# A change to a kernel

A Trainium2 kernel in Tile. Each change is traced through the code before it is run; then its result is given, and at the end why.

## The inputs

From the reference program:

~~~python
kernel_name = 'mk_adj_preln_d4_adj_256_4adb9f'
~~~

The reference program's inputs, by name, type and shape:

~~~text
x: float32 [128, 64, 256]
adj: float32 [64, 64]
L0_gnn_W1: float32 [512, 256]
L0_gnn_b1: float32 [512]
L0_gnn_g1: float32 [512]
L0_gnn_be1: float32 [512]
L0_gnn_W2: float32 [256, 512]
L0_gnn_b2: float32 [256]
L0_gnn_g2: float32 [256]
L0_gnn_be2: float32 [256]
L1_gnn_W1: float32 [256, 128]
L1_gnn_b1: float32 [128]
L1_gnn_W2: float32 [128, 256]
L1_gnn_b2: float32 [256]
L2_gnn_Wg0: float32 [256, 256]
L2_gnn_bg0: float32 [256]
L2_gnn_Wg1: float32 [256, 256]
L2_gnn_bg1: float32 [256]
L2_gnn_Wih: float32 [4, 1024, 256]
L2_gnn_Whh: float32 [4, 1024, 256]
L2_gnn_bih: float32 [4, 1024]
L2_gnn_bhh: float32 [4, 1024]
L3_gnn_W_lin: float32 [256, 256]
L3_gnn_W_val: float32 [256, 256]
L3_gnn_a: float32 [4, 64]
L3_gnn_W_out: float32 [256, 256]
L3_gnn_src: int32 [512]
L3_gnn_dst: int32 [512]
~~~

## The kernel

This version passes the check below. Parts that the changes do not touch are left out, as marked.

~~~python
from contextlib import ExitStack
import concourse.bass as bass
import concourse.tile as tile
from concourse import mybir
from concourse.masks import make_identity
from concourse._compat import with_exitstack
F32 = mybir.dt.float32
I32 = mybir.dt.int32
AF = mybir.ActivationFunctionType
ALU = mybir.AluOpType
AX = mybir.AxisListType
PSUM = bass.MemoryType.PSUM
# ... lines 13 to 18 left out
class Ops:
# ... lines 20 to 30 left out
    def ts(self, o, a, s1, op0, s2=None, op1=None):
        if op1 is None:
# ... lines 33 to 35 left out
    def stt(self, o, a, s, b, op0, op1, acc=None):
        if acc is None:
# ... lines 38 to 52 left out
class Eig:
    def __init__(self, tc, ctx, k):
        self.tc, self.nc, self.k = tc, tc.nc, k
        self.o = Ops(tc.nc)
        self.pool = ctx.enter_context(tc.tile_pool(name="eig", bufs=1))
        self.ps = ctx.enter_context(tc.tile_pool(name="eigps", bufs=2, space=PSUM))
        self.tiles = {}
# ... lines 60 to 65 left out
    def psum(self, n):
        return self.ps.tile([64, n], F32, name="eps")
# ... lines 68 to 75 left out
    def rsqrt(self, out, name, h):
        o = self.o
        t = self.root2(name, h)
        o.recip(out, t)
        o.ts(out, out, 2.0, ALU.mult)
# ... lines 81 to 99 left out
        self.P = t("P", 1)
# ... lines 101 to 127 left out
    def tridiagonal(self, S):
# ... lines 129 to 134 left out
        E = t("E", 64)
# ... lines 136 to 173 left out
        X = self.mm(ident[:, 62:63].to_broadcast([64, 64]), A)
        o.copy(E[:, 62:63], X[:, 63:64])
        dc = t("dc", 1)
        self.col_of(dc[:], A)
        D = t("D", 64)
        self.row_of(D[:], dc[:])
        return D, E, QT
    def split(self, D, E):
# ... lines 182 to 263 left out
        dc, ec = t("dc", 1), t("ec", 1)
        self.col_of(dc[:], d[:])
        self.col_of(ec[:], ez[:])
        DE = t("DE", 2, 16)
        for x, col in ((0, dc), (1, ec)):
# ... lines 269 to 280 left out
    def leaves_begin(self, DE, n):
# ... lines 282 to 306 left out
        H = t("H", 16, 8)
# ... lines 308 to 313 left out
    def sweep(self):
# ... lines 315 to 356 left out
        M, MR, NM = s16("M"), s16("MR"), s16("NM")
        o.ts(msk[:], J16, ln[:], ALU.is_ge, isq[:], ALU.mult)
        o.stt(M[:], J16, m[:], msk[:], ALU.is_lt, ALU.mult)
        o.ts(x[:], m[:], -1.0, ALU.add)
        o.stt(MR[:], J16, x[:], msk[:], ALU.is_lt, ALU.mult)
        o.ts(NM[:], M[:], -1.0, ALU.mult, 1.0, ALU.add)
# ... lines 363 to 403 left out
        o.cp(S[:, 0:15], M[:, 0:15], H[:, 0:15, 0])
        o.cp(C[:, 0:15], M[:, 0:15], H[:, 0:15, 1])
# ... lines 406 to 428 left out
        self.rsqrt(rn[:], "q_n", h[:])
# ... lines 430 to 450 left out
        o.cp(d[:, 1:16], M[:, 0:15], nd[:, 0:15])
# ... lines 452 to 497 left out
    def merge(self, QT, lam, w, rho, N):
# ... lines 499 to 501 left out
        same = self.SAME[:] if N == 32 else self.ones[:]
        s1 = lambda x: t("m_" + x, 1)
        s64 = lambda x: t("m_" + x, 64)
        DR, lt, eq, P = s64("DR"), s64("lt"), s64("eq"), s64("P")
# ... lines 506 to 514 left out
        X = t("X", N, 4)
# ... lines 516 to 540 left out
        CUR, NP, NN = t("CUR", 4), t("NP", 3), t("NN", 3)
# ... lines 542 to 546 left out
        for j in range(1, N):
            qc, dc, zc = (CUR[:, i:i + 1] for i in range(3))
# ... lines 549 to 551 left out
            o.sub(dt[:], dn, dc)
# ... lines 553 to 567 left out
            o.stt(NP[:, 1:2], dc, c2[:], a[:], ALU.mult, ALU.add)
            o.ts(a[:], dc, s2[:], ALU.mult)
# ... lines 570 to 582 left out
        D, Zr, F = R3[:, 0, :], R3[:, 1, :], R3[:, 2, :]
# ... lines 584 to 668 left out
        self.rsqrt(rr[:], "m_v", xx[:])
# ... lines 670 to 676 left out
    def vectors(self, S, U, UT):
        o, t = self.o, self.t
        D, E, QhT = self.tridiagonal(S)
# ... lines 680 to 686 left out
        o.copy(U, self.mm(GT[:], Z[:])[:])
        o.copy(UT, self.mm(Z[:], GT[:])[:])
GRID = 64
class Ordered:
    def __init__(self, owner, engine):
        self.owner, self.engine, self.last, self.hold = owner, engine, None, None
    def __getattr__(self, name):
        method = getattr(self.engine, name)
        def call(*a, **kw):
            i = method(*a, **kw)
            behind = self.last if self.owner.ordered else self.hold
            if behind is not None:
                self.owner.tc.add_manual_dep(i.ins, behind.ins.name, mybir.DependencyInfo(
                    mybir.DependencyClass.NoSync, mybir.DependencyReason.DATA), reason="issue order")
            if self.hold is None:
# ... lines 702 to 714 left out
        self.at = None
class Plan:
# ... lines 717 to 720 left out
    def place(self, x, at):
        x.at = at
        self.free[x.engine] = at + x.busy
        self.steps.append(x)
        if x.bank is not None:
            self.opened.append(x.bank)
    def start(self, x):
        needs, at = list(x.needs), self.free[x.engine]
        if x.bank is not None and len(self.opened) >= self.banks:
            needs += self.opened[-self.banks]
        for y in needs:
            if y.at is None:
# ... lines 733 to 735 left out
    def fill(self, engine, until):
        while True:
            best = None
            for x in self.queue[engine][:12]:
                at = self.start(x)
                if at is not None and at + x.busy <= until + self.slack[engine] and (best is None or at < best[0]):
                    best = at, x
            if best is None:
# ... lines 744 to 764 left out
class Fast:
    def __init__(self, tc, ctx, k):
        self.tc, self.nc, self.k = tc, k.nc, k
        self.o = Ops(k.nc)
        self.pool = ctx.enter_context(tc.tile_pool(name="fast", bufs=1))
        self.rows = ctx.enter_context(tc.tile_pool(name="fastr", bufs=3))
        self.ps = ctx.enter_context(tc.tile_pool(name="fastps", bufs=2, space=PSUM))
        self.psv = ctx.enter_context(tc.tile_pool(name="fastvps", bufs=1, space=PSUM))
        self.tiles = {}
# ... lines 774 to 777 left out
    def mm(self, *terms, p=64, n=64):
        ps = self.ps.tile([p, n], F32, name="fps")
        for i, (a, b) in enumerate(terms):
            self.nc.tensor.matmul(ps[:], a, b, start=i == 0, stop=i == len(terms) - 1)
        return ps
    def act(self, out, a, f, **kw):
        return self.nc.scalar.activation(out, a, f, **kw)
# ... lines 785 to 795 left out
        self.P = t("P", 64, 1)
# ... lines 797 to 820 left out
        X = self.X0 = t("X0", 128, 64)
# ... lines 822 to 826 left out
    def tridiagonal(self, S, made, plan):
# ... lines 828 to 840 left out
        def keep(name, a, b):
            now[name] = self.mm((a, b))
        d = go("T", lambda: keep("p", S, self.JR[:]), [made], 0.3, 0.5)
        d = go("V", lambda: o.copy(m[:], now["p"][:]), [d], 0.15, 0.28)
        d = go("T", lambda: keep("p", self.JR[:], m[:]), [d], 0.3, 0.5)
        rest = go("V", lambda: o.copy(A[:], now["p"][:]), [d], 0.15, 0.28)
        d = go("T", lambda: keep("p", bc(ident[:64, 63:64]), A[:]), [rest], 0.3, 0.5)
        def first():
            x = now["x"] = self.rows.tile([64, 65], F32, name="f_x", bufs=4)
# ... lines 850 to 857 left out
    def householder(self, c, now, go, row, h, rest, scalars, square):
# ... lines 859 to 866 left out
        def zy():
            now["zp"] = self.ps.tile([64, 64], F32, name="fps")
            nc.tensor.matmul(now["zp"][:, 0:c], bc(ident[0:c, c - 1:c], c), A[0:c, 0:c], start=True, stop=True)
            now["yp"] = self.ps.tile([64, 64], F32, name="fps")
# ... lines 871 to 874 left out
        def row_uk():
            nc.sync.dma_start(V[c:c + 1, 0:c], now["x"][0:1, 0:c])
            now["uk"] = self.rows.tile([64, 64], F32, name="f_uk")
            self.act(now["uk"][:, 0:c], x(0, c), AF.Copy, scale=KAP[:, c:c + 1])
# ... lines 879 to 884 left out
        def outer():
            uk, v = now["uk"], now["v"]
            p = now["p"] = self.ps.tile([64, 64], F32, name="fps")
            nc.tensor.matmul(p[0:c, 0:c], uk[0:1, 0:c], v[0:1, 0:c], start=True, stop=False)
            nc.tensor.matmul(p[0:c, 0:c], v[0:1, 0:c], uk[0:1, 0:c], start=False, stop=True)
        def row_x():
            now["x"] = self.rows.tile([64, 65], F32, name="f_x", bufs=4)
# ... lines 892 to 915 left out
    def reflectors(self):
# ... lines 917 to 919 left out
        p = self.ps.tile([64, 64], F32, name="fps")
# ... lines 921 to 924 left out
        N, NT, B = t("N0", 64, 64), t("NT0", 64, 64), t("B0", 64, 64)
        o.stt(N[:], self.mm((VT[:], VT[:]))[:], kc[:], self.low[:], ALU.mult, ALU.mult)
        p = self.ps.tile([64, 64], F32, name="fps")
        nc.tensor.transpose(p[:], N[:], ident)
        self.act(NT[:], p[:], AF.Copy)
        self.act(B[:], V[:], AF.Copy, scale=kc[:])
# ... lines 931 to 942 left out
    def scale(self):
# ... lines 944 to 952 left out
        D = t("D", 64, 64)
# ... lines 954 to 985 left out
    def poly(self, X, each):
        o, nc, t = self.o, self.nc, self.t
        PB = t("PB", 128, 33, 64)
        W = t("W", 128, 64)
# ... lines 990 to 1000 left out
    def values(self):
# ... lines 1002 to 1026 left out
        p = self.ps.tile([64, 65], F32, name="fps")
# ... lines 1028 to 1052 left out
    def twisted(self):
# ... lines 1054 to 1057 left out
        M, DR = t("M", 128, 64), t("DR", 128, 2, 64)
        o.ts(M[:], self.DD[:], nl[:], ALU.subtract)
        D, R = DR[:, 0, :], DR[:, 1, :]
        o.copy(D[:, 0:1], M[:, 0:1])
        nc.vector.memset(R[:, 63:64], 0.0)
        for s in range(63):
            o.recip(R[:, s:s + 1], D[:, s:s + 1])
            o.ts(D[:, s + 1:s + 2], R[:, s:s + 1], self.E2[:, s + 1:s + 2], ALU.mult, M[:, s + 1:s + 2], ALU.add)
# ... lines 1066 to 1069 left out
        o.sub(g[:], D[0:64, :], M[0:64, :])
# ... lines 1071 to 1133 left out
    def verdict(self, U):
# ... lines 1135 to 1168 left out
        p = self.mm((U, U))
        o.sub(row[:], p[:], self.k.ident[:64, :64])
        o.mul(row[:], row[:], row[:])
        o.red(x[:], row[:], ALU.max)
        o.ts(c[:], x[:], 2e-5 ** 2, ALU.is_le)
        good(c[:])
        bad, li = t("k_bad", 64, 1), t("k_badi", 64, 1, dt=I32)
        o.ts(bad[:], ok[:], 1.0, ALU.not_equal)
        p = self.mm((self.k.ones[:64, 0:64], bad[:]), n=1)
        o.copy(li[:], p[:])
        return li
    def vectors(self, U, UT):
        o, nc, t = self.o, self.nc, self.t
        self.scale()
        self.reflectors()
        self.values()
        self.twisted()
        ZT = t("ZT", 64, 64)
        p = self.ps.tile([64, 64], F32, name="fps")
        nc.tensor.transpose(p[:], self.zs[:], self.k.ident[:64, :64])
        self.act(ZT[:], p[:], AF.Copy)
        o.copy(U, self.mm((self.GT[:], ZT[:]))[:])
        self.act(UT, self.mm((ZT[:], self.GT[:]))[:], AF.Copy)
        return self.verdict(U)
B, N, D = 128, 64, 256
P = 128
NB = 16
TPB = 4
BT = 512
E = 512
HEADS = 4
NG = 4
LN_EPS = 1e-5
BN_EPS = 1e-5
class Ring:
    def __init__(self, places):
        self.places, self.k = places, 0
    def next(self):
        self.k += 1
        return self.places[(self.k - 1) % len(self.places)]
class Kernel:
    def __init__(self, tc, ctx, io):
        self.tc, self.nc, self.ctx, self.io = tc, Engines(tc), ctx, io
        self.o = Ops(self.nc)
        self.const = ctx.enter_context(tc.tile_pool(name="const", bufs=1))
        self.copies = 0
    def c(self, name, *shape, dt=F32):
        return self.const.tile(list(shape), dt, name=name)
    def mm(self, out, lhsT, rhs, start=True, stop=True):
        self.nc.tensor.matmul(out, lhsT, rhs, start=start, stop=stop)
    def act(self, out, a, f, **kw):
        self.nc.scalar.activation(out, a, f, **kw)
    def move(self, out, a):
        self.copies += 1
        if self.copies % 2:
            self.o.copy(out, a)
        else:
            self.act(out, a, AF.Copy)
    def rsqrt(self, pool, out, v, tag):
        o, sh = self.o, list(v.shape)
        y = pool.tile(sh, F32, name=tag + "_y")
        r = pool.tile(sh, F32, name=tag + "_r")
        self.act(y[:], v, AF.Sqrt)
        o.recip(r[:], y[:])
        o.mul(r[:], r[:], v)
        o.add(r[:], r[:], y[:])
        o.recip(r[:], r[:])
        o.ts(out, r[:], 2.0, ALU.mult)
    def begin(self):
        nc, o, io = self.nc, self.o, self.io
        self.ident = self.c("ident", P, P)
        make_identity(nc, self.ident)
        self.ones = self.c("ones", P, P)
        nc.vector.memset(self.ones[:], 1.0)
        self.A, self.AT = self.c("A", N, N), self.c("AT", N, N)
        nc.sync.dma_start(self.A[:], io["adj"])
        nc.sync.dma_start(self.AT[:], io["adj_t"])
        self.X = []
        for i in range(NB):
            self.X.append(self.c(f"X{i}", P, TPB, D))
            self.load_x(i)
# ... lines 1250 to 1264 stand in the diff
        I = self.ident[:N, :N]
        self.I2 = self.c("I2", N, P)
        o.copy(self.I2[:, 0:N], I)
# ... lines 1268 to 1274 stand in the diff
        V = lambda emit, *needs, busy=0.09, ready=0.22: plan.chain("V", emit, needs, busy, ready)
        now = {}
        def keep(name, a, b, p=64):
            now[name] = fast.mm((a, b), p=p)
        came = plan.chain("T", lambda: None, (), 0.0, 3.0)
        d = V(lambda: o.red(rs[:], self.A[:], ALU.add), came)
        d = V(lambda: o.red(cs[:], self.AT[:], ALU.add), came)
        g = V(lambda: o.stt(junk[:], self.A[:], 1.0, I, ALU.mult, ALU.mult, acc=dg[:]), came, busy=0.2, ready=0.3)
        d = V(lambda: o.add(cs[:], cs[:], rs[:]), d)
        d = deg0 = V(lambda: o.sub(deg[:, 0:1], cs[:], dg[:]), d, g)
        d = V(lambda: o.ts(deg[:, 1:2], deg[:, 0:1], 1.0, ALU.add), d)
        m = d = V(lambda: o.ts(dm[:], deg[:], 1e-30, ALU.max), d)
        q = plan.chain("S", lambda: self.act(y[:], dm[:], AF.Sqrt), [d], 0.13, 0.25)
        l = V(lambda: o.add(L[:], self.A[:], self.AT[:]), came)
        l = V(lambda: o.ts(L[:], L[:], -0.5, ALU.mult), l)
        l = V(lambda: o.stt(L[:], I, deg[:, 0:1], L[:], ALU.mult, ALU.add), l, deg0, ready=0.3)
        z = V(lambda: o.ts(pos[:], deg[:, 0:1], 0.0, ALU.is_gt), deg0)
        d = V(lambda: o.recip(r[:], y[:]), q)
        d = V(lambda: o.mul(r[:], r[:], dm[:]), d)
        d = V(lambda: o.add(r[:], r[:], y[:]), d)
        d = V(lambda: o.recip(r[:], r[:]), d)
        d = h = V(lambda: o.ts(di[:], r[:], 2.0, ALU.mult), d)
        d = z = V(lambda: o.mul(di[:, 0:1], di[:, 0:1], pos[:]), d, z)
        d = V(lambda: o.ts(dd[:, 0, :], I, di[:, 0:1], ALU.mult), d, busy=0.15, ready=0.28)
        d = plan.chain("T", lambda: keep("s", L[:], dd[:, 0, :]), [d, l], 0.3, 0.5)
        made = V(lambda: o.ts(self.S[:], now["s"][:], di[:, 0:1], ALU.mult), d, busy=0.15, ready=0.28)
        V = lambda emit, *needs: plan.beside("V", emit, needs, 0.15, 0.3)
        a = V(lambda: o.add(An[:], self.A[:], I), came)
        d = V(lambda: o.ts(dd[:, 1, :], I, di[:, 1:2], ALU.mult), h)
        def hat():
            now["h"] = fast.psv.tile([P, N], F32, name="fvps")
            self.mm(now["h"][:N, :], An[:], dd[:, 1, :])
        def both():
            now["b"] = fast.psv.tile([P, N], F32, name="fvps")
            self.mm(now["b"][:], self.I2[:], Ah[:])
        d = plan.beside("T", hat, [a, d], 0.3, 0.5)
        d = V(lambda: o.ts(Ah[:], now["h"][:N, :], di[:, 1:2], ALU.mult), d)
        d = plan.beside("T", both, [d], 0.3, 0.5)
        d = V(lambda: o.copy(self.BDH[0:64, 0:64], now["b"][0:64, :]), d)
        return made, V(lambda: o.copy(self.BDH[64:128, 64:128], now["b"][64:128, :]), d)
    def eigenvectors(self):
        nc = self.nc
        self.U, self.UT = self.c("U", N, N), self.c("UT", N, N)
        with ExitStack() as ex:
            fast = Fast(self.tc, ex, self)
            fast.constants()
            plan = Plan(dict(T=0.6, S=0.3, V=0.3), 5)
            made, mixes = self.adjacency(fast, plan)
            self.open0(ex)
            self.hidden0(plan, mixes)
            fast.tridiagonal(self.S[:], made, plan)
            nc.ordered = True
            plan.emit()
            nc.ordered = False
# ... lines 1329 to 1345 stand in the diff
        for name, bufs in pools:
# ... lines 1347 to 1357 stand in the diff
        for j in range(TPB):
            nc.vector.bn_stats(st[:, j, :], X[:, j, :])
        for j in range(TPB):
            nc.vector.bn_aggr(mv[:, j, :], st[:, j, :])
# ... lines 1362 to 1369 stand in the diff
        n = len(blocks) * TPB
        st = pool.tile([P, n, 6], F32, name="m_st")
        d, v, y, r, m = (pool.tile([P, n], F32, name="m_" + x) for x in "dvyrm")
        m0, m1, q0, q1 = (st[:, :, x] for x in (1, 4, 2, 5))
        one = lambda k, i, j: ("V", lambda: nc.vector.bn_stats(st[:, TPB * k + j, :], self.X[i][:, j, :]))
        steps = [one(k, i, j) for k, i in enumerate(blocks) for j in range(TPB)]
        steps += [("V", lambda: o.sub(d[:], m0, m1)),
                  ("V", lambda: o.add(v[:], q0, q1)),
                  ("V", lambda: o.add(m[:], m0, m1)),
                  ("V", lambda: o.mul(d[:], d[:], d[:])),
                  ("V", lambda: o.stt(v[:], d[:], D / 4.0, v[:], ALU.mult, ALU.add)),
                  ("V", lambda: o.ts(v[:], v[:], 1.0 / D, ALU.mult, LN_EPS, ALU.add)),
                  ("S", lambda: self.act(y[:], v[:], AF.Sqrt)),
                  ("V", lambda: o.recip(r[:], y[:])),
                  ("V", lambda: o.mul(r[:], r[:], v[:])),
                  ("V", lambda: o.add(r[:], r[:], y[:])),
                  ("V", lambda: o.recip(r[:], r[:])),
                  ("V", lambda: o.ts(r[:], r[:], 2.0, ALU.mult)),
                  ("V", lambda: o.stt(m[:], m[:], -0.5, r[:], ALU.mult, ALU.mult))]
        r, m = (x[:].rearrange("p (i t) -> p i t", t=TPB) for x in (r, m))
        return r, m, steps
    def mix(self, psum, h, bd, out):
        for dc in range(2):
            p = psum.tile([P, BT], F32, name="ps")
            for j in range(TPB):
                self.mm(p[:, j * P:(j + 1) * P], h[:, j, dc * P:(dc + 1) * P], bd[:])
            out(dc, p)
    def weights(self, pool, name, ap):
        K, M = ap.shape
        t = pool.tile([P, K // P, M], F32, name=name)
        self.nc.sync.dma_start(t[:], ap.rearrange("(k p) m -> p k m", p=P))
        return t
    def columns(self, pool, name, ap):
        t = pool.tile([P, ap.shape[0] // P], F32, name=name)
        with self.nc.allow_non_contiguous_dma("a few values"):
            self.nc.sync.dma_start(t[:], ap.rearrange("(k p) -> p k", p=P))
        return t
    def everywhere(self, pool, name, ap):
        t = pool.tile([P, ap.shape[0]], F32, name=name)
        self.nc.sync.dma_start(t[:], ap.partition_broadcast(P))
        return t
    def affine(self, pool, tag, mean, var, b, g, be):
        o, n = self.o, b.shape[1]
        v, sc, sh, y, r = (pool.tile([P, n], F32, name=tag + x) for x in ("_v", "_sc", "_sh", "_y", "_r"))
        return sc, sh, [
            ("V", lambda: o.ts(v[:], var, BN_EPS, ALU.add)),
            ("S", lambda: self.act(y[:], v[:], AF.Sqrt)),
            ("V", lambda: o.recip(r[:], y[:])),
            ("V", lambda: o.mul(r[:], r[:], v[:])),
            ("V", lambda: o.add(r[:], r[:], y[:])),
            ("V", lambda: o.recip(r[:], r[:])),
            ("V", lambda: o.ts(sc[:], r[:], 2.0, ALU.mult)),
            ("V", lambda: o.mul(sc[:], sc[:], g[:])),
            ("V", lambda: o.add(v[:], mean, b[:])),
            ("V", lambda: o.sub(sh[:], b[:], v[:])),
            ("V", lambda: o.mul(sh[:], sh[:], sc[:])),
            ("V", lambda: o.add(sh[:], sh[:], be[:]))]
    def add_transposed(self, psum, i, source, name="pt"):
        for jj in range(0, TPB, 2):
            p = psum.tile([P, 2, D], F32, name=name)
            for j in range(2):
                for dc in range(2):
                    self.nc.tensor.transpose(p[:, j, dc * P:(dc + 1) * P], source(dc, jj + j), self.ident[:])
            x = self.X[i][:, jj:jj + 2, :]
            self.o.add(x, x, p[:])
    def part(self, i, dc):
        q = i % 4
        return self.big[i // 4][:, dc, q * BT:(q + 1) * BT]
    def nodes(self, q):
        return self.big[q][:].rearrange("p c (n b) -> p c n b", b=32)
    def open0(self, ctx):
        io = self.io
        cx, (self.w0, self.p0, self.ps0) = self.stage([("l0w", 1), ("l0", 2), ("l0ps", 5)])
        ctx.enter_context(cx)
        w = self.w0
        self.W0 = self.weights(w, "w0_1", io["L0_gnn_W1_t"]), self.weights(w, "w0_2", io["L0_gnn_W2_t"])
        self.v0 = [self.columns(w, "w0_" + n, io["L0_gnn_" + n]) for n in "b1 g1 be1 b2 g2 be2".split()]
        self.st1 = w.tile([P, 4, NB, 6], F32, name="st1")
        self.sums = w.tile([P, 2, 2, NB], F32, name="sums")
    def hidden(self, i, hc):
        return (self.X[i][:].rearrange("p (c t) d -> p c (t d)", c=2)[:, hc, :] if hc < 2
                else self.part(i, hc - 2))
    def hidden0(self, plan, mixes):
        nc, pool, psum, W1 = self.nc, self.p0, self.ps0, self.W0[0]
        beside, used, banks = plan.beside, {}, []
        for i in range(NB):
            if i % 4 == 0:
# ... lines 1457 to 1459 left out
                for n, (engine, emit) in enumerate(steps):
                    if n < 4 * TPB:
                        d.append(beside("V", emit, [came[n // TPB]] if came else [], 0.36, 0.45))
# ... lines 1463 to 1467 left out
    def hidden_block(self, i, r, m, plan, needs, used):
        nc, pool, psum, W1 = self.nc, self.p0, self.ps0, self.W0[0]
        beside, now = plan.beside, {}
        def relu(j):
            if j == 0:
                now["z"] = pool.tile([P, 4, BT], F32, name="z", bufs=3)
                now["h"] = now["z"][:, 0:2, :].rearrange("p c (t d) -> p (c t) d", d=D)
            self.act(now["h"][:, j, :], self.X[i][:, j, :], AF.Relu, scale=r[:, i % 4, j:j + 1],
                     bias=m[:, i % 4, j:j + 1])
        def mix(dc):
            p = now["m", dc] = psum.tile([P, BT], F32, name="ps")
            for j in range(TPB):
                self.mm(p[:, j * P:(j + 1) * P], now["h"][:, j, dc * P:(dc + 1) * P], self.BDH[:])
        def product(hc, kc):
            if kc == 0:
                now["p", hc] = psum.tile([P, BT], F32, name="ps")
            self.mm(now["p", hc][:], W1[:, kc, hc * P:(hc + 1) * P], now["z"][:, 2 + kc, :], kc == 0, kc == 1)
        h = [beside("S", lambda j=j: relu(j), needs, 0.52, 0.6) for j in range(TPB)]
        mixed = []
        for dc in range(2):
            bank = []
            x = beside("T", lambda dc=dc: mix(dc), h, 0.98, 1.1, bank)
            x = beside("S", lambda dc=dc: self.act(now["z"][:, 2 + dc, :], now["m", dc][:], AF.Copy), [x], 0.55, 0.65)
            bank.append(x)
            mixed.append(x)
        used[i], banks = [], []
        for hc in range(4):
            bank = []
            x = beside("T", lambda hc=hc: product(hc, 0), mixed, 0.86, 0.9, bank)
            x = beside("T", lambda hc=hc: product(hc, 1), [x], 0.86, 1.0)
            used[i].append(x)
            bank.append(beside("V", lambda hc=hc: nc.vector.bn_stats(self.st1[:, hc, i, :], now["p", hc][:]), [x],
                               0.62, 0.7))
            bank.append(beside("S", lambda hc=hc: self.act(self.hidden(i, hc), now["p", hc][:], AF.Copy),
                               [x] + h, 0.55, 0.65))
            banks += bank
        return banks
    def features0(self, plan, made, used):
        nc, o, pool, psum, W2 = self.nc, self.o, self.p0, self.ps0, self.W0[1]
        b1, g1, be1, b2, g2, be2 = self.v0
        beside, w = plan.beside, self.w0
        mv = w.tile([P, 4, 2], F32, name="bn1_mv")
        def sequence(steps, d):
            for engine, emit in steps:
                d = [beside(engine, emit, d, 0.12, 0.25)]
            return d
        flat = lambda x: x.rearrange("p s f -> p (s f)")
        d = [beside("V", lambda j=j: nc.vector.bn_aggr(mv[:, j, :], flat(self.st1[:, j, :, :])), made, 0.5, 0.65)
             for j in range(4)]
        sc1, sh1, steps = self.affine(w, "bn1", mv[:, :, 0], mv[:, :, 1], b1, g1, be1)
        ready = sequence(steps, d)
        st, m0 = w.tile([P, 2, 6], F32, name="bn2_st"), w.tile([P, 2, 2], F32, name="bn2_m")
        less = w.tile([P, 2], F32, name="bn2_less")
        s1, s2 = self.sums[:, 0], self.sums[:, 1]
        shifted, done = [], []
        for i in range(NB):
            now = {}
            def relu(hc, i=i, now=now):
                if hc == 0:
                    now["z"] = pool.tile([P, 4, BT], F32, name="z", bufs=3)
                self.act(now["z"][:, hc, :], self.hidden(i, hc), AF.Relu, scale=sc1[:, hc:hc + 1],
                         bias=sh1[:, hc:hc + 1])
                if hc == 3:
                    self.load_x(i)
            def product(oc, kc, i=i, now=now):
                if kc == 0:
                    now["p", oc] = psum.tile([P, BT], F32, name="ps")
                self.mm(now["p", oc][:], W2[:, kc, oc * P:(oc + 1) * P], now["z"][:, kc, :], kc == 0, kc == 3)
            def out(oc, i=i, now=now):
                self.act(self.part(i, oc), now["p", oc][:], AF.Copy, accum_out=s1[:, oc, i:i + 1])
            def square(oc, i=i, now=now):
                self.act(now["p", oc][:], now["p", oc][:], AF.Square, bias=less[:, oc:oc + 1],
                         accum_out=s2[:, oc, i:i + 1])
            z = [beside("S", lambda hc=hc, f=relu: f(hc), ready + used[13 + i],
                        0.7, 0.78) for hc in range(4)]
            used[16 + i] = []
            for oc in range(2):
                bank, x = [], None
                for kc in range(4):
                    x = beside("T", lambda oc=oc, kc=kc, f=product: f(oc, kc), [z[kc]] + ([x] if x else []), 0.86, 1.0,
                               None if kc else bank)
                used[16 + i].append(x)
                e = beside("S", lambda oc=oc, f=out: f(oc), [x] + z, 0.65, 0.8)
                bank.append(e)
                if i == 0:
                    x = beside("V", lambda oc=oc, now=now: nc.vector.bn_stats(st[:, oc, :], now["p", oc][:]), [x], 0.62, 0.7)
                    bank.append(x)
                    d = sequence([("V", lambda oc=oc: nc.vector.bn_aggr(m0[:, oc, :], st[:, oc, :])),
                                  ("V", lambda oc=oc: o.ts(less[:, oc:oc + 1], m0[:, oc, 0:1], -1.0, ALU.mult)),
                                  ("V", lambda oc=oc: o.ts(s2[:, oc, 0:1], m0[:, oc, 1:2], float(BT), ALU.mult))], [x])
                    shifted += d
                    done += d + [e]
                else:
                    x = beside("S", lambda oc=oc, f=square: f(oc), [e] + shifted, 0.65, 0.8)
                    bank.append(x)
                    done += [e, x]
        t = [w.tile([P, 2], F32, name="bn2_" + x) for x in "abc"]
        mean, var, q = (x[:] for x in t)
        sc2, sh2, steps = self.affine(self.const, "bn2", mean, var, b2, g2, be2)
        self.affine2 = sc2, sh2
        sequence([("V", lambda: o.red(mean, s1, ALU.add)),
                  ("V", lambda: o.red(var, s2, ALU.add)),
                  ("V", lambda: o.ts(mean, mean, 1.0 / (NB * BT), ALU.mult)),
                  ("V", lambda: o.add(q, mean, less[:])),
# ... lines 1572 to 1582 stand in the diff
        with cx:
            W1 = self.weights(w, "w1_1", io["L1_gnn_W1"])
# ... lines 1585 to 1593 stand in the diff
                if i + 1 < NB:
                    hs[i + 1] = self.norm(pool, i + 1)
                h = hs.pop(i)
                a = pool.tile([P, 2, BT], F32, name="a")
                self.mix(psum, h, self.BDU, lambda dc, p: self.move(a[:, dc, :], p[:]))
                p = psum.tile([P, BT], F32, name="ps")
                for kc in range(2):
                    self.mm(p[:], W1[:, kc, :], a[:, kc, :], kc == 0, kc == 1)
                z = pool.tile([P, BT], F32, name="z")
                self.act(z[:], p[:], AF.Relu, bias=b1[:, 0:1])
                for jj in range(0, TPB, 2):
                    p = ps2.tile([P, 2, D], F32, name="pt")
                    for j in range(2):
                        self.mm(p[:, j, :], z[:, (jj + j) * P:(jj + j + 1) * P], W2[:, 0, :])
                    y = pool.tile([P, 2, D], F32, name="y")
                    o.add(y[:], p[:], b2[:, None, :].to_broadcast([P, 2, D]))
                    p = ps2.tile([P, 2, D], F32, name="pt")
                    self.mm(p[:].rearrange("p a b -> p (a b)"), self.BDUT[:], y[:].rearrange("p a b -> p (a b)"))
                    x = self.X[i][:, jj:jj + 2, :]
                    o.add(x, x, p[:])
    def layer2(self):
        self.adjacency_layers()
        self.windows()
    def adjacency_layers(self):
        nc, o, io = self.nc, self.o, self.io
        cx, (w, pool, psum, ps2) = self.stage([("l2w", 1), ("l2", 2), ("l2ps", 4), ("l2bps", 2)])
        with cx:
            W0 = self.weights(w, "w2_0", io["L2_gnn_Wg0"])
            W1 = self.weights(w, "w2_1", io["L2_gnn_Wg1"])
            b0 = w.tile([1, D], F32, name="w2_b0")
            nc.sync.dma_start(b0[:], io["L2_gnn_bg0"][None, :])
            b1 = self.everywhere(w, "w2_b1", io["L2_gnn_bg1"])
            rs = w.tile([1, P], F32, name="w2_rs")
            p = psum.tile([P, BT], F32, name="ps")
            for j in range(2):
                self.mm(p[0:1, j * N:(j + 1) * N], self.ones[:N, 0:1], self.AT[:])
            o.copy(rs[:], p[0:1, 0:P])
            B0, N0 = w.tile([P, 2, P], F32, name="w2_B"), w.tile([P, 2, N], F32, name="w2_N")
            p = psum.tile([P, BT], F32, name="ps")
            for hc in range(2):
                self.mm(p[:, hc * P:(hc + 1) * P], b0[0:1, hc * P:(hc + 1) * P], rs[:])
            o.copy(B0[:], p[:, 0:2 * P].rearrange("p (h t) -> p h t", h=2))
            o.ts(N0[:], B0[:, :, 0:N], -1.0, ALU.mult)
            p = psum.tile([P, BT], F32, name="ps")
            for kc in range(2):
                self.mm(p[:, 0:D], B0[:, kc, :], W1[:, kc, :], kc == 0, kc == 1)
            o.add(b1[:], b1[:], p[:, 0:D])
            for i in range(NB):
                if i == 2:
                    with ExitStack() as ce:
                        epool = ce.enter_context(self.tc.tile_pool(name="l3e", bufs=1, side="right"))
                        epsum = ce.enter_context(self.tc.tile_pool(name="l3eps", bufs=1, space=PSUM))
                        nc.vector.hold, nc.scalar.hold, nc.tensor.hold = nc.vector.last, nc.scalar.last, nc.tensor.last
                        self.edges(self.w3, epool, epsum)
                        nc.vector.hold = nc.scalar.hold = nc.tensor.hold = None
                h = self.norm(pool, i)
                nc.sync.dma_start(self.spilled(i), self.X[i][:])
                a = pool.tile([P, 2, BT], F32, name="a")
                self.mix(psum, h, self.BDA, lambda dc, p: self.move(a[:, dc, :], p[:]))
                g = pool.tile([P, 2, BT], F32, name="g")
                for hc in range(2):
                    p = psum.tile([P, BT], F32, name="ps")
                    for kc in range(2):
                        self.mm(p[:], W0[:, kc, hc * P:(hc + 1) * P], a[:, kc, :], kc == 0, kc == 1)
                    o.tt(g[:, hc, :].rearrange("p (b n) -> p b n", n=N), p[:].rearrange("p (b n) -> p b n", n=N),
                         N0[:, hc, None, :].to_broadcast([P, BT // N, N]), ALU.max)
                y = pool.tile([P, TPB, D], F32, name="y")
                for jj in range(0, TPB, 2):
                    p = ps2.tile([P, 2, D], F32, name="pt")
                    for j in range(2):
                        for kc in range(2):
                            self.mm(p[:, j, :], g[:, kc, (jj + j) * P:(jj + j + 1) * P], W1[:, kc, :],
                                    kc == 0, kc == 1)
                    o.add(y[:, jj:jj + 2, :], p[:], b1[:, None, :].to_broadcast([P, 2, D]))
                v = self.nodes(i // 4)
                b = 8 * (i % 4)
                self.mix(psum, y, self.BDA, lambda dc, p: self.act(
                    v[:, dc, :, b:b + 8].rearrange("p n b -> p b n"), p[:].rearrange("p (b n) -> p b n", n=N), AF.Relu))
    def windows(self):
        nc, o, io = self.nc, self.o, self.io
        cx, (w, wq, gp, tp, zp, psum, pst) = self.stage([("lsw", 1), ("lswq", 1), ("lsg", 2), ("lst", 2), ("lsz", 2),
                                                         ("lsps", 7), ("lstps", 1)], "tile")
        with cx:
            bias = w.tile([P, 4, 8], F32, name="ls_b")
            bh = w.tile([P, 4, 8], F32, name="ls_bh")
            with nc.allow_non_contiguous_dma("a few values"):
                nc.sync.dma_start(bias[:], io["L2_gnn_bih"].rearrange("q (k p) -> p q k", p=P))
                nc.sync.dma_start(bh[:], io["L2_gnn_bhh"].rearrange("q (k p) -> p q k", p=P))
            o.add(bias[:], bias[:], bh[:])
# ... lines 1683 to 1685 left out
            self.lp = gp, tp, zp, psum, bias
            def load(ap, n, x):
                if x is None:
# ... lines 1689 to 1711 left out
            for p in range(1, 5):
# ... lines 1713 to 1716 left out
                for q in range(NG):
                    w0 = 0
                    for k in range(parts):
                        w1 = w0 + (nw - w0) // (parts - k)
                        chunks.append((q, w0, w1))
                        w0 = w1
                for n in range(0, len(chunks), 2):
                    if n == 2 and p < 4:
                        ready = weights(p + 1)
                    if n == 2 and p == 4:
                        self.fetch(0, 8)
                        for i in range(8):
                            self.back(i, pst, "pt")
                    two = [dict(q=q, w0=w0, w1=w1) for q, w0, w1 in chunks[n:n + 2]]
# ... lines 1731 to 1737 left out
    def back(self, i, psum, name):
        a = self.w3.tile([P, 2, BT], F32, name="ls_t", bufs=1)
        v, b = self.nodes(i // 4), 8 * (i % 4)
        for dc in range(2):
            self.move(a[:, dc, :].rearrange("p (b n) -> p b n", n=N),
                      v[:, dc, :, b:b + 8].rearrange("p n b -> p b n"))
        self.add_transposed(psum, i, lambda dc, j: a[:, dc, j * P:(j + 1) * P], name)
    def spilled(self, i):
        return self.xs[i * BT:(i + 1) * BT, :].rearrange("(t p) d -> p t d", p=P)
    def lstm(self, p, t, ch, Ws):
        o = self.o
        gp, tp, zp, psum, bias = self.lp
        w0, w1, H = ch["w0"], ch["w1"], self.nodes(ch["q"])
        nw = w1 - w0
        W = nw * 16
        at = slice(t + p * w0, t + p * (w1 - 1) + 1, p)
# ... lines 1754 to 1769 left out
        def gates(xs, fs):
            G = gp.tile([P, 2, 1024], F32, name="ls_g")
            if p == 1 and len(xs) == 1:
                for k in range(2):
                    ps = psum.tile([P, BT], F32, name="ps")
                    for kc in range(2):
                        self.mm(ps[:, 0:2 * W].rearrange("p (w b) -> p w b", b=32), Ws[0]["A"][k][kc][:, xs[0], :],
                                node(kc), kc == 0, kc == 1)
                    self.act(G[:, 0, 2 * W * k:2 * W * (k + 1)].rearrange("p (h w b) -> p h w b", h=2, b=16),
                             ps[:, 0:2 * W].rearrange("p (w h b) -> p h w b", h=2, b=16), fs[0],
                             bias=bias[:, p - 1, 2 * xs[0] + k:2 * xs[0] + k + 1])
# ... lines 1781 to 1784 left out
            def product(m, bank, first):
                if first:
                    banks[bank] = psum.tile([P, 2, 256], F32, name="ps")
# ... lines 1788 to 1795 left out
            def b(x, k):
                return bias[:, p - 1, 2 * x + k:2 * x + k + 1]
            Z = zp.tile([P, 2, 256], F32, name="ls_z")[:, 0:n, 0:W]
            U = self.u_.next().rearrange("p (x w) -> p x w", x=2)[:, 0:n, 0:W]
# ... lines 1800 to 1802 left out
            o.add(U, Z, product(7, "f", True))
            o.add(V[:, :, 1, 1], U, product(5, "d", True))
            a = product(2, "a", False)
            for i, x in enumerate(xs):
                self.act(V[:, i, 0, 0], a[:, i], fs[i], bias=b(x, 0))
            o.add(V[:, :, 1, 0], Z, product(4, "f", False))
            for i, x in enumerate(xs):
                self.act(V[:, i, 1], V[:, i, 1], fs[i], bias=b(x, 1))
            o.add(V[:, :, 0, 1], Z, product(3, "d", False))
            for i, x in enumerate(xs):
                self.act(V[:, i, 0, 1], V[:, i, 0, 1], fs[i], bias=b(x, 0))
# ... lines 1814 to 1833 left out
    def edges(self, w, pool, psum):
# ... lines 1835 to 1859 left out
        ps = [psum.tile([P, E], F32, name=f"ps{x}") for x in range(2)]
        for c in range(4):
            o.ts(cmp[:], row[:], key[:, c:c + 1], ALU.is_lt)
            o.red(rank[:, c:c + 1], cmp[:], ALU.add)
            perm = pool.tile([P, E], F32, name="ed_perm", bufs=2)
            o.ts(perm[:], J[:], rank[:, c:c + 1], ALU.is_equal)
            for x in range(2):
                self.mm(ps[x][:], col[:, x, c:c + 1].to_broadcast([P, P]), perm[:], c == 0, c == 3)
        srt = []
        for x in range(2):
            s = pool.tile([P, E], F32, name=f"ed_s{x}")
            o.copy(s[:], ps[x][:])
# ... lines 1872 to 1878 left out
        for a, y in ((self.OS, self.OST), (self.OD, self.ODT)):
            p = psum.tile([P, 4, N], F32, name="ps0")
# ... lines 1881 to 1892 left out
        p = psum.tile([P, E], F32, name="ps0")
# ... lines 1894 to 1897 left out
        self.act(self.logA[:], p[0:1, :], AF.Ln, bias=eps[:])
# ... lines 1899 to 1905 left out
    def layer3(self):
        nc, o, io = self.nc, self.o, self.io
        cx, (w,) = self.stage([("l3x", 1)], "tile")
        with cx:
            cy, pools = self.stage([("l3", 2), ("l3v", 2), ("l3s", 1), ("l3r", 6), ("l3ps", 5), ("l3cps", 1), ("l3yps", 1)], "tile")
            with cy:
# ... lines 1912 to 1924 left out
                for g in range(8 * NG + LAG + 2):
# ... lines 1926 to 1943 left out
                    if g < 8:
                        self.back(8 + g, pools[4], "ps")
# ... lines 1946 to 1951 left out
    def turned(self, st, i, pool, vp, sp, rp, psum, psc, psy):
        h = self.norm(pool, i)
        hT = st["hT"] = pool.tile([P, 2, BT], F32, name="hT", bufs=1)
        for dc in range(2):
            p = psum.tile([P, BT], F32, name="ps")
            for j in range(TPB):
                self.nc.tensor.transpose(p[:, j * P:(j + 1) * P], h[:, j, dc * P:(dc + 1) * P], self.ident[:])
            self.move(hT[:, dc, :], p[:])
    def queries(self, st, i, WQV, pool, vp, sp, rp, psum, psc, psy):
        o, hT = self.o, st["hT"]
        Q = rp.tile([P, TPB, D], F32, name="Q", bufs=2)
        V = st["V", i] = rp.tile([P, TPB, D], F32, name="XV", bufs=7)
        st["Q", i] = Q
        for j in range(TPB):
            p = psum.tile([P, BT], F32, name="ps")
# ... lines 1967 to 1973 left out
        lin, pr = st["lin", i // 4], sp.tile([P, TPB, D], F32, name="lin_p")
        o.mul(pr[:], Q[:], self.a02[:, None, :].to_broadcast([P, TPB, D]))
# ... lines 1976 to 1980 left out
    def score(self, st, g, pool, vp, sp, rp, psum, psc, psy):
        rs = st["r"] = []
        Q = st["Q", g // 2]
        for fc in range(2):
            for k in range(4):
                s = slice(64 * (k % 2), 64 * (k % 2) + 64)
                p = psum.tile([P, E], F32, name="ps")
                self.mm(p[:], Q[s, 2 * (g % 2) + k // 2, fc * P:(fc + 1) * P], self.S2[s, :])
                r = rp.tile([P, E], F32, name="r", bufs=8)
                self.act(r[:], p[:], AF.Relu)
# ... lines 1991 to 2001 left out
    def softmax(self, st, q, pool, vp, sp, rp, psum, psc, psy):
# ... lines 2003 to 2005 left out
        e, m, m2 = (vp.tile([P, E], F32, name="sm_" + x, bufs=1) for x in ("e", "m", "m2"))
# ... lines 2007 to 2019 left out
    def edgewise(self, st, q, pool, vp, sp, rp, psum, psc, psy):
        nc, o, e = self.nc, self.o, st["e", q]
        at = st["at", q] = vp.tile([P, 4, 2, 8, 2, HEADS], F32, name="at")
        p = psum.tile([P, 4, P], F32, name="ps")
# ... lines 2024 to 2029 left out
    def between(self, st, g, pool, vp, sp, rp, psum, psc, psy):
        o, at, i = self.o, st["at", g // 8], g % 8
        A = psum.tile([P, 2, HEADS, N], F32, name="ps")
        for c in range(0, 4, 2):
            W = []
            for x in range(2):
                w = vp.tile([P, 2, 8, N], F32, name="aw", bufs=5)
# ... lines 2037 to 2045 left out
    def weighted(self, st, g, pool, vp, sp, rp, psum, psc, psy):
# ... lines 2047 to 2054 left out
        y = st["y", g] = vp.tile([P, 2, 2, 2, N], F32, name="y", bufs=3)
# ... lines 2056 to 2058 left out
    def output(self, st, g, WO, pool, vp, sp, rp, psum, psc, psy):
        y = st["y", g]
        p = psum.tile([P, 2, D], F32, name="ps")
# ... lines 2062 to 2068 left out
    def run(self):
        self.begin()
        dram = self.ctx.enter_context(self.tc.tile_pool(name="xs", bufs=1, space=bass.MemoryType.DRAM))
        self.xs = dram.tile([B * N, D], F32, name="xs")
        cx, pools = self.stage([(f"big{q}", 1) for q in range(NG)])
        with cx:
# ... lines 2075 to 2077 left out
            self.w3 = self.ctx.enter_context(self.tc.tile_pool(name="l3w", bufs=1, side="right"))
# ... lines 2079 to 2081 left out
def kernel_body(ctx: ExitStack, tc: tile.TileContext, io: dict):
# ... lines 2083 to 2111 left out
~~~

## The check

Each version is built for the chip and then run in the instruction-level simulator with its race detector on. The run must end, and the outputs must be finite and agree with the reference within bounds. A version can fail by a data race, a semaphore race, a deadlock, NaN or inf, wrong values, a read of memory that it has not written, or a refusal by the build. The simulator fills memory that was never written with NaN and refuses most reads of bytes that still belong to an earlier tile. Tile gives a tile its slot at its first write; tiles of one tag take their slots in the order in which the code first writes them, while other ready work may be reordered; a deadlock over slots is found when the kernel is built.

## Change 1, to the kernel above

~~~diff
--- before.py
+++ after.py
@@ -1250,15 +1250,11 @@
     def load_x(self, i):
         x = self.io["x"].rearrange("b n d -> (b n) d")
         self.nc.sync.dma_start(self.X[i][:], x[i * BT:(i + 1) * BT, :].rearrange("(t p) d -> p t d", p=P))
-    def block_diagonal(self, name, M, psum):
-        nc = self.nc
-        bd = self.c(name, P, P)
-        nc.vector.memset(bd[:], 0.0)
-        p = psum.tile([P, N], F32, name="adj_ps")
+    def block_diagonal(self, bd, M, psum):
+        p = psum.tile([P, N], F32, name="ps")
         self.mm(p[:], self.I2[:], M)
         self.o.copy(bd[0:64, 0:64], p[0:64, :])
         self.o.copy(bd[64:128, 64:128], p[64:128, :])
-        return bd
     def adjacency(self, fast, plan):
         nc, o = self.nc, self.o
         t = lambda n, *s: fast.t("a_" + n, N, *s)
@@ -1268,7 +1264,10 @@
         o.copy(self.I2[:, N:P], I)
         self.S = self.c("S", N, N)
         self.BDH = self.c("BDH", P, P)
+        self.BDA, self.BDU, self.BDUT = (self.c(n, P, P) for n in ("BDA", "BDU", "BDUT"))
         nc.vector.memset(self.BDH[:], 0.0)
+        for bd in (self.BDA, self.BDU, self.BDUT):
+            nc.gpsimd.memset(bd[:], 0.0)
         rs, cs, dg, deg, junk = t("rs", 1), t("cs", 1), t("dg", 1), t("deg", 2), t("junk", N)
         di, dm, pos, y, r = t("di", 2), t("dm", 2), t("pos", 1), t("y", 2), t("r", 2)
         dd, An, Ah, L = t("dd", 2, N), t("An", N), t("Ah", N), t("L", N)
@@ -1329,17 +1328,21 @@
             left = fast.vectors(self.U[:], self.UT[:])
             plan.rest()
             plan.emit()
+            for bd, M in ((self.BDU, self.U), (self.BDUT, self.UT), (self.BDA, self.AT)):
+                self.block_diagonal(bd, M[:], self.ps0)
+            for i in range(2):
+                self.end0(i, self.ps0, "ps")
+            self.norm0 = self.factors(self.const, 0)
             bad = nc.values_load(left[0:1, 0:1], min_val=0, max_val=64)
         with self.tc.If(bad > 0):
             with ExitStack() as ex:
                 eig = Eig(self.tc, ex, self)
                 eig.constants()
                 eig.vectors(self.S[:], self.U[:], self.UT[:])
-        with ExitStack() as cx:
-            psum = cx.enter_context(self.tc.tile_pool(name="adjps", bufs=2, space=PSUM))
-            self.BDA = self.block_diagonal("BDA", self.AT[:], psum)
-            self.BDU = self.block_diagonal("BDU", self.U[:], psum)
-            self.BDUT = self.block_diagonal("BDUT", self.UT[:], psum)
+            with ExitStack() as cx:
+                psum = cx.enter_context(self.tc.tile_pool(name="adjps", bufs=2, space=PSUM))
+                self.block_diagonal(self.BDU, self.U[:], psum)
+                self.block_diagonal(self.BDUT, self.UT[:], psum)
     def stage(self, pools, waits="pool"):
         cx = ExitStack()
         got = []
@@ -1347,11 +1350,9 @@
             kw = dict(space=PSUM) if name.endswith("ps") else {}
             got.append(cx.enter_context(self.tc.tile_pool(name=name, bufs=bufs, reuse_waits=waits, **kw)))
         return cx, got
-    def norm(self, pool, i, h=None):
+    def factors(self, pool, i):
         nc, o = self.nc, self.o
         X = self.X[i]
-        if h is None:
-            h = pool.tile([P, TPB, D], F32, name="h")
         st = pool.tile([P, TPB, 6], F32, name="n_st")
         mv = pool.tile([P, TPB, 2], F32, name="n_mv")
         v, r, m = (pool.tile([P, TPB], F32, name="n_" + x) for x in "vrm")
@@ -1362,8 +1363,13 @@
         o.ts(v[:], mv[:, :, 1], LN_EPS, ALU.add)
         self.rsqrt(pool, r[:], v[:], "n")
         o.stt(m[:], mv[:, :, 0], -1.0, r[:], ALU.mult, ALU.mult)
+        return r, m
+    def norm(self, pool, i, h=None, by=None):
+        if h is None:
+            h = pool.tile([P, TPB, D], F32, name="h")
+        r, m = by or self.factors(pool, i)
         for j in range(TPB):
-            self.act(h[:, j, :], X[:, j, :], AF.Relu, scale=r[:, j:j + 1], bias=m[:, j:j + 1])
+            self.act(h[:, j, :], self.X[i][:, j, :], AF.Relu, scale=r[:, j:j + 1], bias=m[:, j:j + 1])
         return h
     def norms(self, pool, blocks):
         nc, o = self.nc, self.o
@@ -1572,11 +1578,11 @@
                   ("V", lambda: o.mul(q, q, q)),
                   ("V", lambda: o.stt(var, var, 1.0 / (NB * BT), q, ALU.mult, ALU.subtract)),
                   ("V", lambda: o.ts(var, var, 0.0, ALU.max))] + steps, done)
-    def end0(self, i, psum):
+    def end0(self, i, psum, name="pt"):
         sc2, sh2 = self.affine2
         for oc in range(2):
             self.act(self.part(i, oc), self.part(i, oc), AF.Identity, scale=sc2[:, oc:oc + 1], bias=sh2[:, oc:oc + 1])
-        self.add_transposed(psum, i, lambda dc, j: self.part(i, dc)[:, j * P:(j + 1) * P])
+        self.add_transposed(psum, i, lambda dc, j: self.part(i, dc)[:, j * P:(j + 1) * P], name)
     def layer1(self):
         o, io = self.o, self.io
         cx, (w, pool, psum, ps2, ps0) = self.stage([("l1w", 1), ("l1", 2), ("l1ps", 3), ("l1bps", 3), ("l1eps", 2)])
@@ -1585,9 +1591,7 @@
             W2 = self.weights(w, "w1_2", io["L1_gnn_W2"])
             b1 = self.columns(w, "w1_b1", io["L1_gnn_b1"])
             b2 = self.everywhere(w, "w1_b2", io["L1_gnn_b2"])
-            self.end0(0, ps0)
-            self.end0(1, ps0)
-            hs = {0: self.norm(pool, 0)}
+            hs = {0: self.norm(pool, 0, by=self.norm0)}
             for i in range(NB):
                 if i + 2 < NB:
                     self.end0(i + 2, ps0)
~~~

### Trace

1. Hunks in order.
 - `block_diagonal` now takes a ready tile `bd`. Its PSUM tile is renamed from "adj_ps" to "ps", and the vector memset is gone.
 - `adjacency` allocates BDA, BDU and BDUT in const, each `[128,128]`, and zeroes them with `nc.gpsimd.memset`.
 - `eigenvectors` builds the three matrices from `self.ps0` inside the fast scope, runs `end0` for blocks 0 and 1, and calls `self.norm0 = self.factors(self.const, 0)`. All of this comes before `values_load`.
 - Inside the If, BDU and BDUT are rebuilt from an "adjps" pool. The unconditional rebuild is removed.
 - `norm` is split into `factors(pool, i)` and the Relu part, with a `by` argument.
 - `end0` gets a tag name, default "pt".
 - `layer1` drops its two `end0` calls and uses `by=self.norm0`.

2. PSUM in the fast scope. The pools are fastps 2 ("fps"), fastvps 1 ("fvps") and l0ps 5 ("ps"), which is 8 banks. The new tile `[P, N]` is 256 B per partition. The tile `[P, 2, D]` in `add_transposed` is 2·256·4 = 2048 B, exactly one bank. Both go under the existing tag "ps", so no ninth bank appears. Had the name stayed "adj_ps" or "pt", a second tag would have opened; passing "ps" to `end0` closes that.

3. Who zeroes the off-diagonal quarters of BDA, BDU and BDUT? `for bd in (...): nc.gpsimd.memset(bd[:], 0.0)` writes the full SBUF tiles, and GpSimd may write SBUF. The copies to `bd[0:64, 0:64]` and `bd[64:128, 64:128]` follow as tracked writes. Both blocks start at partition 0 or 64 on source and destination. The matmul has `I2` `[64,128]` against `[64,64]`, giving `[128,64]`, a legal shape.

4. Are the sources written? `self.U` and `self.UT` are written at the end of `fast.vectors` (`o.copy(U, ...)`, `self.act(UT, ...)`). AT comes from the DMA in `begin`. If `bad > 0`, `eig.vectors` rewrites U and UT, and the two rebuilds stand after it, inside the same If. BDA depends only on AT and needs no rebuild. The "adjps" pool opens after the Eig stack has closed: 2 banks. This place holds.

5. `end0(0)` and `end0(1)` before the If. They need `self.affine2`, set when `features0` runs; the call itself is in unseen lines, but `plan.rest()` and `plan.emit()` come before. They also need `part(0..1, oc)` from `out`, and `X[0]`, `X[1]` reloaded by `self.load_x(i)` at `hc == 3`. All are tile accesses traced earlier, so the dependencies are recorded. In `layer1` the loop's `end0(i + 2, ps0)` starts at block 2, so no block is finished twice or missed.

6. Does `factors` still see the finished `X[0]`? It is called after `end0(0)`, whose last act is `self.o.add(x, x, p[:])` for jj = 0 and 2. The statistics are read after both adds, and nothing printed changes `X[0]` before `norm(pool, 0, by=self.norm0)` reads it. The values would be right.

7. The new pool for `factors`. Previously its tiles came from "l1" or "l2", each with bufs 2. Now the first call passes `self.const`, opened as `tc.tile_pool(name="const", bufs=1)`. Names in order are "n_st", "n_mv", then `name="n_" + x` for "vrm": "n_v", "n_r", "n_m". Next, `self.rsqrt(pool, r[:], v[:], "n")` makes `y` as `tag + "_y"` = "n_y" and its own `r` as `tag + "_r"` = "n_r". The name "n_r" thus occurs twice, for two distinct tiles of shape `[128,4]`.

8. Do equal names share a slot? Kernel-wide, the name acts as the tag: `name="ps"` is asked for again and again under variables `p`, `A` and `now["p", oc]`, with the pool's bufs as the number of banks. `psum.tile([P, 4, N], F32, name="ps0")` in `edges` reuses the place of `ps[0]` in a bufs=1 pool. So const has exactly one slot for "n_r".

9. Run of `rsqrt` with one slot. Call the outer tile R (from `factors`) and the inner tile r.
 - R has had its tile() call but no write, so it holds no slot.
 - `self.act(y[:], v, AF.Sqrt)` writes n_y.
 - `o.recip(r[:], y[:])` is the first write of r; r takes the single "n_r" slot.
 - `mul`, `add` and the second `recip` work on r in place.
 - `o.ts(out, r[:], 2.0, ALU.mult)` reads r and is the first write of `out` = R. R needs an "n_r" slot.
 The slot is freed when every accessor of r is done, and this `ts` is one of them. The `ts` waits for a release that depends on the `ts` itself.

10. Can anything break the cycle? Reordering cannot: R has no earlier writer, and r has a reader in the very instruction that first writes R. No `bufs=` override stands on either tile() call. With bufs=2 in "l1" and "l2", r took one slot and R the other, so the clash was harmless there. The affine code in const, `affine(self.const, "bn2", ...)`, writes its steps inline with five different names ("_v", "_sc", "_sh", "_y", "_r") and never calls `rsqrt`, so it has no such pair.

11. Remaining places, briefly. In `norm` with `by`, `r, m` would be const tiles that live on, and the Relu reads them by `r[:, j:j + 1]`, which are legal `[P,1]` scalars. The added const space is three 512 B matrices that were there already, plus small statistics tiles.

12. Weighing. Data flow, banks, zeroing and the fallback branch all close. The doubled name "n_r" in a one-slot pool is certain on every schedule and needs no runtime input. The scheduler should find the slot wait unsatisfiable while building, before any value is computed. The forecast is a deadlock at the last instruction of `rsqrt` called from `factors(self.const, 0)`.

Verdict before the run: it deadlocks (chance of passing: 4 in 100).

### Result

The version deadlocked.

~~~text
DeadlockException: Deadlock detected!
Tile n_r_3942 (needed by I-3960, InstTensorScalarPtr from kernel.py::696) is waiting for a slot of tag 'n_r' (without tag= or offset=, a tile's tag is its name) of pool 'const' (bufs=1); all of that tag's slots are held by n_r_3954.
Tile n_r_11143 (needed by I-11161, InstTensorScalarPtr from kernel.py::696) is waiting for a slot of tag 'n_r' (without tag= or offset=, a tile's tag is its name) of pool 'l1' (bufs=2); all of that tag's slots are held by n_r_11067, n_r_11155.
Tile n_mv_11293 (needed by I-11301, InstBNStatsAggregate from kernel.py::696) is waiting for a slot of tag 'n_mv' (without tag= or offset=, a tile's tag is its name) of pool 'l1' (bufs=2); all of that tag's slots are held by n_mv_11141, n_mv_11217.
Tile n_st_11444 (needed by I-11449, InstBNStats from kernel.py::696) is waiting for a slot of tag 'n_st' (without tag= or offset=, a tile's tag is its name) of pool 'l1' (bufs=2); all of that tag's slots are held by n_st_11292, n_st_11368.
If the tiles on a line above must be live at the same time, raise bufs= for their tag or give some of them another tag.
  line 2112, in kernel: with _tile.TileContext(nc) as tc:
~~~

## Trying a fix

Step 9 found it. n_r_3942 is the outer tile of `factors(self.const, 0)`, needed by the closing multiply I-3960; n_r_3954 is the inner tile of `rsqrt`, which holds the only slot. The three 'l1' lines likely follow from this stall. A repair can separate the names.

~~~diff
--- before.py
+++ after.py
@@ -1362,5 +1362,5 @@
             nc.vector.bn_aggr(mv[:, j, :], st[:, j, :])
         o.ts(v[:], mv[:, :, 1], LN_EPS, ALU.add)
-        self.rsqrt(pool, r[:], v[:], "n")
+        self.rsqrt(pool, r[:], v[:], "nq")
         o.stt(m[:], mv[:, :, 0], -1.0, r[:], ALU.mult, ALU.mult)
         return r, m
~~~

The inner tiles become "nq_y" and "nq_r", so the last multiply can give "n_r" its own slot in const. In "l1" and the other pools of `norm`, the outer and inner tiles no longer compete either. Each pool gains one small tag, 16 B per tile before padding. The risk is a tight SBUF total or a fault in the early `end0` and `factors` that the deadlock hid; banks and data flow appear closed. Chance of passing: 85 in 100.

The patched version passed the check.

The pass confirms that separate names end the self-wait, that the early `end0` and `factors` build and agree in the simulator, and that the branch rebuilds build; the patched version was not run on a chip. The patch cures the fault, adds no order and gives up no part of the change, only one small tag per pool. That the 'l1' lines follow from the stall remains likely: they went with it, but no run tested them apart.

## Why change 1 failed

A tile without tag= or offset= has its name as its tag, as the message states, and a slot is taken at the first write. An instruction that reads one tile and first writes another of the same tag needs two slots. Before the change `factors`' lines stood in `norm`, whose printed pools "l1", "l2" and, by the parameters of `turned`, "l3" have bufs 2, one slot for each tile.

On a chip. The build stops while the instructions are being ordered, so no program exists and nothing reaches a chip.

The trace in hindsight. Steps 7 to 10 decided it, and the message confirms them. One statement of step 7 is incomplete: it says the tiles came from "l1" or "l2", but `turned` also calls `self.norm(pool, i)`, and its parameters match the layer 3 pools, of which the first is "l3" with bufs 2. The forecast does not depend on it. Step 8 inferred from the uses of `name="ps"` and `name="ps0"` that equal names share slots, and the message states it. Step 5 rested partly on left-out lines for the call of `features0`; the patched version keeps the early `end0` calls and passed, so they are sound under this check. The trace did not foresee the further "l1" lines of the message, and named no second fault; the run showed none.

To carry over. When a helper is called with a different pool, list the names of all tiles it and its callees make there, and compare tiles of equal tag (the name, where no tag= or offset= is given) that live together with the bufs of that tag in the new pool. An instruction that reads one and first writes the other needs two slots.
